# A change to a kernel

A Trainium2 kernel in raw Bass. Each change is traced through the code before it is run; then its result is given, and at the end why.

## The reference

~~~python
import numpy as np
import jax
import jax.numpy as jnp
def _softmax(x, axis=-1):
    return jax.nn.softmax(x, axis=axis)
def _gelu(x):
    return jax.nn.gelu(x, approximate=True)
def _silu(x):
    return jax.nn.silu(x)
def _sigmoid(x):
    return jax.nn.sigmoid(x)
def _layernorm(x, axis=-1, eps=1e-5):
    m = jnp.mean(x, axis=axis, keepdims=True)
    v = jnp.var(x, axis=axis, keepdims=True)
    return (x - m) / jnp.sqrt(v + eps)
def _scatter_add(tgt, idx, src, axis=0):
    return tgt.at[idx].add(src)
def _segment_sum(src, seg, n):
    return jax.ops.segment_sum(src, seg, n)
kernel_name = 'mk_adj_resnorm_d1_adj_64_16c427'
def setup_inputs(seed: int = 0):
    np.random.seed(seed)
    _w = jnp.asarray
    def _rec_inputs():
        import jax
        import jax.numpy as jnp
        _gk = jax.random.key(seed)
        x = -9.806e-05 + 1 * jax.random.normal(jax.random.fold_in(_gk, 1), (8192, 64), jnp.float32)
        _a = jax.random.bernoulli(jax.random.fold_in(_gk, 2), 0.00195312, (8192, 8192))
        _a = jnp.logical_or(_a, jnp.swapaxes(_a, -1, -2))
        _a = jnp.logical_or(_a, jnp.eye(8192, dtype=bool))
        _af = _a.astype(jnp.float32)
        adj = _af
        return x, adj
    x, adj = _rec_inputs()
    def _L0_gnn_setup():
        import jax, jax.numpy as jnp
        import numpy as np
        N, D_IN, D_OUT = (8192, 64, 64)
        MAX_NEIGH = 100
        DECAY = 0.5
        key = jax.random.key(seed)
        k1, k2, k3, k4 = jax.random.split(key, 4)
        stdv = 1.0 / np.sqrt(D_OUT)
        inputs = {'input': jax.random.normal(k1, (N, D_IN), dtype=jnp.float32), 'adj': jax.random.randint(k2, (N, N), 0, 2).astype(jnp.float32), 'weight': jax.random.uniform(k3, (D_IN, D_OUT), minval=-stdv, maxval=stdv, dtype=jnp.float32), 'bias': jax.random.uniform(k4, (D_OUT,), minval=-stdv, maxval=stdv, dtype=jnp.float32)}
        return inputs
    _L0_gnn_all = _L0_gnn_setup()
    _L0_gnn_in = {k: v for k, v in _L0_gnn_all.items() if k in ('weight', 'bias', )}
    del _L0_gnn_all
    return {
        "x": x,
        "adj": adj,
        "L0_gnn_weight": _L0_gnn_in["weight"],
        "L0_gnn_bias": _L0_gnn_in["bias"],
    }
def reference(x, adj, L0_gnn_weight, L0_gnn_bias):
    import jax
    import jax.numpy as jnp
    def _L0_gnn_ref(input, adj, weight, bias):
        import jax, jax.numpy as jnp
        import numpy as np
        N, D_IN, D_OUT = (8192, 64, 64)
        MAX_NEIGH = 100
        DECAY = 0.5
        support = input @ weight
        mask = (adj != 0).astype(support.dtype)
        rank = jnp.cumsum(mask, axis=1)
        deg = rank[:, -1:]
        k = jnp.minimum(deg, float(MAX_NEIGH))
        pos = rank - (deg - k)
        w = mask * jnp.where(pos > 0, DECAY ** (k - pos), 0.0)
        out = w @ support + bias
        return out
    x = _layernorm(x + _L0_gnn_ref(x, adj, L0_gnn_weight, L0_gnn_bias), axis=-1)
    return x
_drawn_inputs = setup_inputs
def setup_inputs(seed=0):
    import zlib
    import numpy as np
    out = dict(_drawn_inputs(seed))
    spreads = {}
    factors = {}
    for name, (base, spread) in spreads.items():
        noise = np.random.default_rng([zlib.crc32(name.encode()), seed]).standard_normal(out[name].shape)
        drawn = base * np.exp(spread * noise) if base else spread * noise
        out[name] = jnp.asarray(drawn.astype(out[name].dtype))
    for name, factor in factors.items():
        out[name] = (out[name] * factor).astype(out[name].dtype)
    return out
~~~

## The kernel

This version passes the check below.

~~~python
def bass_decayed_graph_layernorm(nc, x_columns, adj_blocks, weight, bias, out):
    from contextlib import ExitStack
    from concourse import mybir
    fp32, bf16, fp16 = mybir.dt.float32, mybir.dt.bfloat16, mybir.dt.float16
    u16, i32 = mybir.dt.uint16, mybir.dt.int32
    ALU = mybir.AluOpType
    ACT = mybir.ActivationFunctionType
    AX = mybir.AxisListType
    P = 128
    D, N = x_columns.shape
    GROUPS, BLOCKS, ROWS = adj_blocks.shape[1], adj_blocks.shape[3], adj_blocks.shape[4]
    CHAINS = 2
    CS = range(CHAINS)
    SLABS = N // (ROWS * CHAINS)
    PAIRS = N // P // 2
    STEPS = SLABS * PAIRS
    BANK = 512
    HALVES = ROWS // BANK
    TILES = ROWS // P
    HI, LO, OVER = 0, 1, 2
    UNITS = 4
    MASKS = 7
    X_BUFFERS = 2
    AHEAD = [6, 4, 2, 1]
    TWO = 2
    WINDOW = slice(96, 128)
    X_LOAD, X_MASK = 6, 12
    WTS = 4
    ADD_X, TURN = 2, (3, 4)
    NORM_FIRST, NORM_LAST = (6, 8), (8, 10)
    PARTS = 2
    assert PARTS * D == P
    MAX_NEIGH = 100
    OWN = 128
    START = 255
    SPENT = START - MAX_NEIGH
    ABSENT = OWN + SPENT
    ONE = (134 << 7) - 128
    SMALL = 127 - MAX_NEIGH
    TOP = 14
    BIAS, MANTISSA = 127, 23
    EPS = 1e-5
    HALF = N // 2
    PREP = BANK // D
    PREPS = N // P // PREP
    LEFT = 2 * PAIRS
    ADDED, TURNED, STATS, MOMENTS, VAR, CENTRED, SCALED = range(1, 8)
    NORM = SCALED
    CONSTS = 12
    LAST_ROW = 64 + P - 1 - 96
    with ExitStack() as ctx:
        def sb(name, shape, dt):
            return ctx.enter_context(nc.sbuf_tensor(name, shape, dt))
        def pb(name, shape, dt):
            return ctx.enter_context(nc.psum_tensor(name, shape, dt))
        def sem(name):
            return ctx.enter_context(nc.semaphore(name))
        adj_ring = [sb(f"adj_ring{r}", [P, BLOCKS, ROWS], fp32) for r in range(UNITS)]
        mask = [sb(f"mask{i}", [P, 2, CHAINS, ROWS], bf16) for i in range(MASKS)]
        left_adj = sb("left_adj", [P, ROWS], fp32)
        left = [sb(f"left{i}", [P, ROWS], bf16) for i in range(X_BUFFERS)]
        rows = [sb(f"rows{i}", [P, CHAINS, ROWS], bf16) for i in range(X_BUFFERS)]
        wts = [[sb(f"wts{c}_{i}", [P, ROWS], bf16) for i in range(WTS)] for c in CS]
        x_cols = sb("x_cols", [P, HALF], fp32)
        x_left = sb("x_left", [P, LEFT], fp32)
        w_sb = sb("w_sb", [P, D], fp32)
        largest = sb("largest", [P, PREPS + 1], fp32)
        largest_row = sb("largest_row", [P, 1], fp32)
        exponent = sb("exponent", [1, 4], fp32)
        scales = sb("scales", [P, 3], fp32)
        ident = sb("ident", [P, P], fp32)
        ones_f = sb("ones_f", [1, P], fp32)
        but_last = sb("but_last", [1, P], fp32)
        shift = sb("shift", [P, 1], fp32)
        first = sb("first", [P, ROWS], bf16)
        support = sb("support", [P, PAIRS, 2, PARTS, D], fp16)
        sup_left = sb("sup_left", [P, PARTS, D], fp16)
        count_hi = sb("count_hi", [P, P], bf16)
        count_lo = sb("count_lo", [P, P], bf16)
        count_all = sb("count_all", [P, P], bf16)
        count_left = [sb(f"count_left{c}", [P, P], bf16) for c in CS]
        count_rows = sb("count_rows", [P, P], bf16)
        bias_sb = sb("bias_sb", [P, 1], fp32)
        sums = [sb(f"sums{c}", [P, ROWS], fp32) for c in CS]
        sup_first = sums[CHAINS - 1][:, 0:PREP * D]
        y = [sb(f"y{c}", [P, TILES, D], fp32) for c in CS]
        halves = [sb(f"halves{c}", [P, TILES, 6], fp32) for c in CS]
        moments = [sb(f"moments{c}", [P, TILES, 2], fp32) for c in CS]
        var = [sb(f"var{c}", [P, TILES], fp32) for c in CS]
        inv = [sb(f"inv{c}", [P, TILES], fp32) for c in CS]
        minus_half = sb("minus_half", [P, TILES], fp32)
        result = [sb(f"result{c}", [P, TILES, D], fp32) for c in CS]
        count = [pb(f"count{c}", [P, ROWS], fp32) for c in CS]
        acc = [pb(f"acc{c}", [P, ROWS], fp32) for c in CS]
        prep_bank = [t[:, h * BANK:(h + 1) * BANK] for t in count + acc for h in range(HALVES)]
        turned, spread_scales = count[0][0:1, 0:P], count[0][:, P:P + 3]
        left_bank = count[0][0:LEFT, 2 * P:2 * P + D]
        prep_steps = [(quarter, b) for first in (0, 1) for b in (LO, HI) for quarter in (first, first + 2)]
        def of_step(s, part):
            quarter, b = prep_steps[s]
            return support[:, quarter * PREP:(quarter + 1) * PREP, b, part, :]
        def unscaled(s):
            return (prep_bank[s] if s else sup_first).rearrange("p (t d) -> p t d", d=D)
        def up_scale(s):
            return scales[:, 2:3]
        const_steps = sem("const_steps")
        consts_made = sem("consts_made")
        w_loaded = sem("w_loaded")
        cols_loaded = [sem(f"cols_loaded{h}") for h in range(2)]
        bias_loaded = sem("bias_loaded")
        x_left_made = sem("x_left_made")
        sup_summed = sem("sup_summed")
        left_summed = sem("left_summed")
        first_copied = sem("first_copied")
        scale_steps = sem("scale_steps")
        largest_found = sem("largest_found")
        turned_made = sem("turned_made")
        scales_spread = sem("scales_spread")
        scales_made = sem("scales_made")
        sup_upper = sem("sup_upper")
        sup_lower = sem("sup_lower")
        adj_loaded = [sem(f"adj_loaded{r}") for r in range(UNITS)]
        left_loaded = sem("left_loaded")
        mask_ready = [sem(f"mask_ready{c}") for c in CS]
        left_ready = sem("left_ready")
        carried = [sem(f"carried{c}") for c in CS]
        row_saved = [sem(f"row_saved{i}") for i in range(MASKS)]
        counted = [sem(f"counted{c}") for c in CS]
        wts_ready = [sem(f"wts_ready{c}") for c in CS]
        summed = [sem(f"summed{c}") for c in CS]
        sums_copied = [sem(f"sums_copied{c}") for c in CS]
        freed = [sem(f"freed{c}") for c in CS]
        turns_made = [sem(f"turns_made{c}") for c in CS]
        norm_steps = [sem(f"norm_steps{c}") for c in CS]
        inverted = [sem(f"inverted{c}") for c in CS]
        stored = [sem(f"stored{c}") for c in CS]
        stored_last = [sem(f"stored_last{c}") for c in CS]
        evictions = []
        for i in range(STEPS):
            evictions += [(LO, i), (HI, i)]
            if i > 0 and i % PAIRS == 0:
                evictions.append((OVER, i // PAIRS - 1))
        evictions.append((OVER, SLABS - 1))
        number = {what: e for e, what in enumerate(evictions)}
        def turning(e):
            b, i = evictions[e]
            return i % PAIRS if b == LO and i >= PAIRS and i % PAIRS in TURN else None
        def chains_of(e):
            return [c for c in CS if TURN[c] != turning(e)] + [c for c in CS if TURN[c] == turning(e)]
        carries = []
        for i in range(STEPS):
            carries.append(i)
            if i > 0 and i % PAIRS == 0:
                carries.append((OVER, i // PAIRS - 1))
        carries.append((OVER, SLABS - 1))
        carry_number = {what: k for k, what in enumerate(carries)}
        units = [(c, i, TWO) for i in range(0, STEPS - TWO, TWO) for c in CS]
        units += [(c, i, 1) for i in range(STEPS - TWO, STEPS) for c in CS]
        unit_of = {(c, i + k): (u, k) for u, (c, i, pairs) in enumerate(units) for k in range(pairs)}
        def compared_by(i):
            return min(STEPS, i + AHEAD[min(i // PAIRS, SLABS - 1)])
        def x_of(slab, c):
            part, first = divmod((c * SLABS + slab) * ROWS, HALF)
            return slice(part * D, (part + 1) * D), slice(first, first + ROWS)
        of_groups = adj_blocks.rearrange("s g p b r -> (s g) p b r")
        block = ctx.enter_context(nc.Block())
        @block.sync
        def _(sp):
            def load(u):
                c, i, pairs = units[u]
                if u >= UNITS:
                    c_before, i_before, pairs_before = units[u - UNITS]
                    sp.wait_ge(mask_ready[c_before], i_before + pairs_before)
                g, k = divmod(i, TWO)
                sp.dma_start(adj_ring[u % UNITS][:, 0:2 * pairs, :],
                             of_groups[c * SLABS * GROUPS + g, :, 2 * k:2 * (k + pairs), :])\
                  .then_inc(adj_loaded[u % UNITS], 16)
            def load_left(slab):
                if slab > 0:
                    sp.wait_ge(left_ready, slab)
                for c in CS:
                    for k in range(2):
                        for b, p in ((HI, P - 1), (LO, 0)):
                            sp.dma_start(left_adj[4 * c + 2 * k + b::8, :],
                                         adj_blocks[c * SLABS + slab, :, p, 2 * k + b, :])\
                              .then_inc(left_loaded, 16)
            for h in range(2):
                sp.dma_start(w_sb[h * D:(h + 1) * D, :], weight).then_inc(w_loaded, 16)
            sp.dma_start(x_cols[0:D, :], x_columns[:, 0:HALF]).then_inc(cols_loaded[0], 16)
            for u in range(UNITS):
                load(u)
            sp.dma_start(bias_sb[D:P, :], bias.rearrange("(d a) -> d a", a=1))\
              .then_inc(bias_loaded, 16)
            for u in range(UNITS, len(units)):
                load(u)
                if u % PAIRS == X_LOAD:
                    load_left(u // PAIRS)
            for c in CS:
                sp.wait_ge(norm_steps[c], SLABS * NORM)
                sp.dma_start(out[c * SLABS + SLABS - 1, :, :, :], result[c][:, :, :])\
                  .then_inc(stored_last[c], 16)
            for c in CS:
                sp.wait_ge(stored[c], (SLABS - 1) * 16)
                sp.wait_ge(stored_last[c], 16)
        @block.gpsimd
        def _(pool):
            def step(made):
                made.then_inc(const_steps, 1)
            for t in [count_hi, count_lo] + count_left:
                step(pool.memset(t[:, :], 0.0))
            step(pool.memset(count_all[:, :], -1.0))
            step(pool.memset(ident[:, :], 0.0))
            step(pool.memset(x_left[:, :], 0.0))
            step(pool.memset(but_last[:, :], 1.0))
            step(pool.memset(shift[:, :], -float(OWN * ABSENT)))
            step(pool.memset(first[:, :], 0.0))
            pool.wait_ge(const_steps, 10)
            for t, later in ((count_hi, 0), (count_lo, 1)):
                step(pool.affine_select(out=t[:, :], in_=t[:, :], compare_op=ALU.is_ge, fill=-1.0,
                                        base=later, pattern=[[1, P]], channel_multiplier=-1))
            pool.wait_ge(const_steps, 12)
            for t, later in ((count_hi, 0), (count_lo, 1)):
                step(pool.affine_select(out=t[:, :], in_=t[:, :], compare_op=ALU.not_equal,
                                        fill=float(OWN), base=-later, pattern=[[-1, P]],
                                        channel_multiplier=1))
            pool.wait_ge(const_steps, 14)
            pool.memset(count_hi[:, P - 1:P], 0.0).then_inc(consts_made, 1)
            pool.memset(count_lo[:, P - 1:P], -1.0 / OWN).then_inc(consts_made, 1)
            pool.memset(count_all[:, P - 1:P], -1.0 / OWN).then_inc(consts_made, 1)
            pool.memset(but_last[0:1, P - 1:P], 0.0).then_inc(consts_made, 1)
            pool.affine_select(out=ident[:, :], in_=ident[:, :], compare_op=ALU.not_equal, fill=1.0,
                               base=0, pattern=[[-1, P]], channel_multiplier=1).then_inc(consts_made, 1)
            pool.memset(ones_f[:, :], 1.0).then_inc(consts_made, 1)
            pool.memset(minus_half[:, :], -0.5).then_inc(consts_made, 1)
            pool.memset(bias_sb[0:D, :], 0.0).then_inc(consts_made, 1)
            pool.memset(sup_left[:, :, :], 0.0).then_inc(consts_made, 1)
            pool.memset(largest[:, PREPS:PREPS + 1], 0.0).then_inc(consts_made, 1)
            pool.affine_select(out=shift[:, :], in_=shift[:, :], compare_op=ALU.not_equal, fill=float(ONE),
                               base=1 - P, pattern=[[0, 1]], channel_multiplier=1).then_inc(consts_made, 1)
            pool.affine_select(out=first[:, :], in_=first[:, :], compare_op=ALU.not_equal, fill=float(START),
                               base=1 - P, pattern=[[0, ROWS]], channel_multiplier=1).then_inc(consts_made, 1)
            pool.wait_ge(consts_made, CONSTS)
            for h in range(2):
                pool.wait_ge(cols_loaded[h], 16)
                if h > 0:
                    pool.wait_ge(x_left_made, h)
                pool.tensor_copy(x_left[h * D:(h + 1) * D, h * PAIRS:(h + 1) * PAIRS]
                                 .rearrange("d (k a) -> d k a", a=2),
                                 x_cols[h * D:(h + 1) * D, :]
                                 .rearrange("d (k a) -> d k a", a=2 * P)[:, :, ::2 * P - 1])\
                    .then_inc(x_left_made, 1)
            pool.wait_ge(x_left_made, 2)
            step(pool.memset(count_rows[:, :], 0.0))
            steps = 15
            pool.wait_ge(const_steps, steps)
            def fill(at, value, base, pattern):
                step(pool.affine_select(out=at, in_=at, compare_op=ALU.not_equal, fill=value,
                                        base=base, pattern=pattern, channel_multiplier=1))
            def by_block(t, a):
                return t[:, 0:LEFT].rearrange("p (k a) -> p k a", a=a)
            for c in CS:
                own = by_block(count_left[c], 4)
                fill(own, OWN + 1.0, 5 - P - 4 * c, [[8, GROUPS], [1, 4]])
                steps += 1
                pool.wait_ge(const_steps, steps)
                fill(own[:, 1:GROUPS, 0], 1.0, 8 - P - 4 * c, [[8, GROUPS - 1]])
                steps += 1
                pool.wait_ge(const_steps, steps)
                fill(own[:, :, 2], 1.0, 6 - P - 4 * c, [[8, GROUPS]])
                steps += 1
                pool.wait_ge(const_steps, steps)
            by_pair = by_block(count_rows, 2)
            for at, value, base, pattern in ((by_pair[:, :, 1], -1.0, 1 - PAIRS, [[1, PAIRS]]),
                                             (by_pair[:, 1:PAIRS, 0], -1.0, 1 - PAIRS, [[1, PAIRS - 1]]),
                                             (by_pair[:, 0:1, 0], 1.0, -LAST_ROW, [[0, 1]])):
                fill(at, value, base, pattern)
                steps += 1
                pool.wait_ge(const_steps, steps)
            for t in rows:
                pool.memset(t[:, :, :], 0.0).then_inc(consts_made, 1)
            pool.wait_ge(consts_made, CONSTS + X_BUFFERS)
            def invert(slab, c):
                pool.wait_ge(norm_steps[c], slab * NORM + VAR)
                pool.tensor_tensor(inv[c][:, :], var[c][:, :], minus_half[:, :], ALU.pow)\
                    .then_inc(inverted[c], 1)
            def store(slab, c):
                pool.wait_ge(norm_steps[c], slab * NORM + SCALED)
                pool.dma_start(out[c * SLABS + slab, :, :, :], result[c][:, :, :])\
                    .then_inc(stored[c], 16)
            def save_row(i):
                slab, n = divmod(i, PAIRS)
                if n == 0 and slab >= X_BUFFERS:
                    for c in CS:
                        pool.wait_ge(counted[c], number[OVER, slab - X_BUFFERS] + 1)
                for c in CS:
                    pool.wait_ge(carried[c], carry_number[i] + 1)
                pool.dma_start(rows[slab % X_BUFFERS][n:n + 1, :, :],
                               mask[i % MASKS][P - 1:P, HI, :, :]).then_inc(row_saved[i % MASKS], 16)
            for i in range(STEPS):
                slab, n = divmod(i, PAIRS)
                save_row(i)
                for c in CS:
                    if slab > 0 and n == NORM_FIRST[c]:
                        invert(slab - 1, c)
                    if slab > 0 and n == NORM_LAST[c]:
                        store(slab - 1, c)
            for c in CS:
                invert(SLABS - 1, c)
        @block.scalar
        def _(act):
            act.dma_start(x_cols[D:P, :], x_columns[:, HALF:N]).then_inc(cols_loaded[1], 16)
            act.wait_ge(sup_summed, 1)
            act.activation(sup_first, prep_bank[0], ACT.Copy).then_inc(first_copied, 1)
            act.wait_ge(scales_made, 1)
            act.activation(of_step(0, 0), unscaled(0), ACT.Copy, scale=up_scale(0)).then_inc(sup_upper, 1)
            act.wait_ge(left_summed, 1)
            act.wait_ge(consts_made, CONSTS)
            act.activation(sup_left[0:LEFT, 0, :], left_bank, ACT.Copy, scale=scales[0:LEFT, 0:1])\
               .then_inc(sup_upper, 1)
            for s in range(1, PREPS):
                act.activation(of_step(s, 0), unscaled(s), ACT.Copy, scale=up_scale(s)).then_inc(sup_upper, 1)
            def weigh(e, c):
                b, i = evictions[e]
                act.wait_ge(counted[c], e + 1)
                if b == HI and i > 1 and i % PAIRS == 1:
                    act.wait_ge(freed[c], i // PAIRS)
                act.activation(wts[c][e % WTS][:, :].bitcast(u16), count[c][:, :], ACT.Relu,
                               bias=shift[:, 0:1], scale=float(OWN)).then_inc(wts_ready[c], 1)
            def copy_sums(slab, c):
                act.wait_ge(summed[c], slab + 1)
                if slab > 0:
                    act.wait_ge(turns_made[c], slab)
                else:
                    act.wait_ge(bias_loaded, 16)
                act.activation(sums[c][:, :], acc[c][:, :], ACT.Identity, bias=bias_sb[:, 0:1],
                               scale=scales[:, 1:2]).then_inc(sums_copied[c], 1)
            for e, (b, i) in enumerate(evictions):
                for c in chains_of(e):
                    weigh(e, c)
                if b == LO and i > 1 and i % PAIRS == 1:
                    for c in CS:
                        copy_sums(i // PAIRS - 1, c)
            for c in CS:
                copy_sums(SLABS - 1, c)
        @block.vector
        def _(dve):
            def compare(i, c):
                j, (u, k) = i % MASKS, unit_of[c, i]
                if i >= MASKS:
                    for d in CS:
                        dve.wait_ge(counted[d], number[HI, i - MASKS] + 1)
                    dve.wait_ge(row_saved[j], (i // MASKS) * 16)
                dve.wait_ge(adj_loaded[u % UNITS], (u // UNITS + 1) * 16)
                dve.tensor_scalar(mask[j][:, :, c, :], adj_ring[u % UNITS][:, 2 * k:2 * k + 2, :],
                                  0.0, None, ALU.not_equal).then_inc(mask_ready[c], 1)
            def compare_left(slab):
                dve.wait_ge(left_loaded, (slab + 1) * 128)
                if slab >= X_BUFFERS:
                    for c in CS:
                        dve.wait_ge(counted[c], number[OVER, slab - X_BUFFERS] + 1)
                dve.tensor_scalar(left[slab % X_BUFFERS][:, :], left_adj[:, :], 0.0, None,
                                  ALU.not_equal).then_inc(left_ready, 1)
            def carry(i, c):
                slab, n = divmod(i, PAIRS)
                rows_of_mask = mask[i % MASKS][WINDOW, HI, c, :]
                dve.wait_ge(mask_ready[c], i + 1)
                if n == 0:
                    dve.wait_ge(consts_made, CONSTS)
                    left_before = first[WINDOW, :]
                else:
                    e = number[LO, i - 1]
                    dve.wait_ge(wts_ready[c], e + 1)
                    left_before = wts[c][e % WTS][WINDOW, :]
                dve.tensor_tensor(rows_of_mask, rows_of_mask, left_before, ALU.subtract)\
                   .then_inc(carried[c], 1)
            def carry_last(slab, c):
                e = number[LO, (slab + 1) * PAIRS - 1]
                dve.wait_ge(wts_ready[c], e + 1)
                dve.wait_ge(consts_made, CONSTS + X_BUFFERS)
                dve.tensor_copy(rows[slab % X_BUFFERS][64:96, c, :], wts[c][e % WTS][WINDOW, :])\
                   .then_inc(carried[c], 1)
            def find_largest(s):
                dve.wait_ge(sup_summed, s + 1)
                if s == 0:
                    dve.wait_ge(first_copied, 1)
                dve.tensor_reduce(largest[:, s:s + 1], unscaled(s), AX.XY, ALU.max,
                                  apply_absolute_value=True).then_inc(scale_steps, 1)
            def find_largest_left():
                dve.wait_ge(left_summed, 1)
                dve.wait_ge(consts_made, CONSTS)
                dve.tensor_reduce(largest[0:LEFT, PREPS:PREPS + 1], left_bank, AX.X, ALU.max,
                                  apply_absolute_value=True).then_inc(scale_steps, 1)
            def find_scales():
                dve.wait_ge(scale_steps, PREPS + 1)
                dve.tensor_reduce(largest_row[:, :], largest[:, :], AX.X, ALU.max).then_inc(largest_found, 1)
                dve.wait_ge(turned_made, 1)
                dve.tensor_reduce(exponent[:, 0:1], turned, AX.X, ALU.max).then_inc(scale_steps, 1)
                dve.wait_ge(scale_steps, PREPS + 2)
                bits = exponent[:, :].bitcast(i32)
                dve.tensor_scalar(bits[:, 1:2], bits[:, 0:1], 255 << MANTISSA, None, ALU.bitwise_and)\
                   .then_inc(scale_steps, 1)
                dve.wait_ge(scale_steps, PREPS + 3)
                least = TOP << MANTISSA
                dve.tensor_scalar(bits[:, 3:4], bits[:, 1:2], float(least), float((SMALL - TOP) << MANTISSA),
                                  ALU.max, ALU.add).then_inc(scale_steps, 1)
                dve.wait_ge(scale_steps, PREPS + 4)
                dve.tensor_scalar(bits[:, 2:3], bits[:, 3:4], -1.0,
                                  float((2 * BIAS + SMALL) << MANTISSA), ALU.mult, ALU.add)\
                   .then_inc(scale_steps, 1)
                dve.wait_ge(scales_spread, 1)
                dve.tensor_copy(scales[:, :], spread_scales).then_inc(scales_made, 1)
            def lower(s):
                dve.wait_ge(sup_upper, s + 1 if s == 0 else s + 2)
                dve.scalar_tensor_tensor(out=of_step(s, 1), in0=unscaled(s), scalar=up_scale(s),
                                         in1=of_step(s, 0), op0=ALU.mult, op1=ALU.subtract)\
                   .then_inc(sup_lower, 1)
            def lower_left():
                dve.wait_ge(sup_upper, 2)
                dve.scalar_tensor_tensor(out=sup_left[0:LEFT, 1, :], in0=left_bank, scalar=scales[0:LEFT, 0:1],
                                         in1=sup_left[0:LEFT, 0, :], op0=ALU.mult, op1=ALU.subtract)\
                   .then_inc(sup_lower, 1)
            def add_x(slab, c):
                rows, cols = x_of(slab, c)
                dve.wait_ge(sums_copied[c], slab + 1)
                dve.tensor_tensor(sums[c][rows, :], sums[c][rows, :], x_cols[rows, cols], ALU.add)\
                   .then_inc(norm_steps[c], 1)
            def take_turned(slab, c):
                dve.wait_ge(turns_made[c], slab + 1)
                dve.tensor_reduce(y[c][:, :, :],
                                  count[c][:, :].rearrange("p (t s d) -> p t d s", s=PARTS, d=D), AX.X, ALU.add)\
                   .then_inc(norm_steps[c], 1)
            def norm_first(slab, c):
                dve.wait_ge(norm_steps[c], slab * NORM + TURNED)
                for t in range(TILES):
                    now = dve.bn_stats(halves[c][:, t, :], y[c][:, t, :])
                now.then_inc(norm_steps[c], 1)
                dve.wait_ge(norm_steps[c], slab * NORM + STATS)
                for t in range(TILES):
                    now = dve.bn_aggr(moments[c][:, t, :], halves[c][:, t, :])
                now.then_inc(norm_steps[c], 1)
                dve.wait_ge(norm_steps[c], slab * NORM + MOMENTS)
                dve.tensor_scalar(var[c][:, :], moments[c][:, :, 1], EPS, None, ALU.add)\
                   .then_inc(norm_steps[c], 1)
            def norm_last(slab, c):
                dve.wait_ge(norm_steps[c], slab * NORM + VAR)
                dve.tensor_tensor(y[c][:, :, :], y[c][:, :, :],
                                  moments[c][:, :, 0:1].broadcast_to([P, TILES, D]), ALU.subtract)\
                   .then_inc(norm_steps[c], 1)
                dve.wait_ge(norm_steps[c], slab * NORM + CENTRED)
                dve.wait_ge(inverted[c], slab + 1)
                if slab > 0:
                    dve.wait_ge(stored[c], slab * 16)
                dve.tensor_tensor(result[c][:, :, :], y[c][:, :, :],
                                  inv[c][:, :].rearrange("p (t a) -> p t a", a=1).broadcast_to([P, TILES, D]),
                                  ALU.mult).then_inc(norm_steps[c], 1)
            done = 0
            for s in range(PREPS):
                if s % 2 == 0:
                    compare(done // CHAINS, done % CHAINS)
                    done += 1
                find_largest(s)
            find_largest_left()
            find_scales()
            lower(0)
            lower_left()
            for s in range(1, PREPS):
                lower(s)
            while done < CHAINS * compared_by(0):
                compare(done // CHAINS, done % CHAINS)
                done += 1
            for i in range(STEPS):
                slab, n = divmod(i, PAIRS)
                for c in CS:
                    carry(i, c)
                    now = max(done, CHAINS * compared_by(i + 1)) if i + 1 < STEPS else done
                    upto = now if c == CHAINS - 1 else (done + now) // 2
                    while done < upto:
                        compare(done // CHAINS, done % CHAINS)
                        done += 1
                if n == X_MASK:
                    compare_left(slab)
                for c in CS:
                    if slab > 0 and n == 0:
                        carry_last(slab - 1, c)
                    if slab > 0 and n == ADD_X:
                        add_x(slab - 1, c)
                    if slab > 0 and n == TURN[c]:
                        take_turned(slab - 1, c)
                    if slab > 0 and n == NORM_FIRST[c]:
                        norm_first(slab - 1, c)
                    if slab > 0 and n == NORM_LAST[c]:
                        norm_last(slab - 1, c)
            for c in CS:
                carry_last(SLABS - 1, c)
            for c in CS:
                add_x(SLABS - 1, c)
            for c in CS:
                take_turned(SLABS - 1, c)
            for c in CS:
                norm_first(SLABS - 1, c)
            for c in CS:
                norm_last(SLABS - 1, c)
        @block.tensor
        def _(pe):
            mm = nc.tensor.matmul
            def halves_of(t):
                return [t[:, h * BANK:(h + 1) * BANK] for h in range(HALVES)]
            pe.wait_ge(w_loaded, 32)
            for h in range(2):
                pe.wait_ge(cols_loaded[h], 16)
            for s in range(0, PREPS, 2):
                for t in range(PREP):
                    for now in (s, s + 1):
                        quarter, b = prep_steps[now]
                        part, tile = divmod(N // P - 1 - 2 * (quarter * PREP + t) - b, HALF // P)
                        part = slice(part * D, (part + 1) * D)
                        from_column = tile * P + (1 if b == LO else 0)
                        last = mm(prep_bank[now][:, t * D:(t + 1) * D], x_cols[part, from_column:from_column + P],
                                  w_sb[part, :], start=True, stop=True)
                        if t == PREP - 1:
                            last.then_inc(sup_summed, 1)
            pe.wait_ge(x_left_made, 2)
            pe.wait_ge(first_copied, 1)
            pe.wait_ge(consts_made, CONSTS)
            mm(left_bank, x_left[:, :], w_sb[:, :], start=True, stop=True).then_inc(left_summed, 1)
            pe.wait_ge(largest_found, 1)
            nc.tensor.transpose(turned, largest_row[:, :], ident[:, :]).then_inc(turned_made, 1)
            pe.wait_ge(scale_steps, PREPS + 5)
            mm(spread_scales[:, 0:2], ones_f[:, :], exponent[:, 2:4], start=True, stop=True)
            mm(spread_scales[:, 2:3], but_last[:, :], exponent[:, 2:3], start=True, stop=True)\
                .then_inc(scales_spread, 1)
            def count_pair(i, c, b):
                m = mask[i % MASKS]
                counts = halves_of(count[c])
                if b == LO:
                    pe.wait_ge(mask_ready[c], i + 1)
                    for h in range(HALVES):
                        mm(counts[h], count_lo[:, :], m[:, LO, c, h * BANK:(h + 1) * BANK],
                           start=True, stop=False)
                    pe.wait_ge(carried[c], carry_number[i] + 1)
                for h in range(HALVES):
                    now = mm(counts[h], (count_all if b == LO else count_hi)[:, :],
                             m[:, HI, c, h * BANK:(h + 1) * BANK], start=b == HI, stop=True)
                now.then_inc(counted[c], 1)
            def count_left_over(slab, c):
                pe.wait_ge(left_ready, slab + 1)
                pe.wait_ge(carried[c], carry_number[OVER, slab] + 1)
                if c == 0:
                    for k in range(MASKS):
                        pe.wait_ge(row_saved[k], len(range(k, (slab + 1) * PAIRS, MASKS)) * 16)
                counts = halves_of(count[c])
                for h in range(HALVES):
                    mm(counts[h], count_left[c][:, :], left[slab % X_BUFFERS][:, h * BANK:(h + 1) * BANK],
                       start=True, stop=False)
                    now = mm(counts[h], count_rows[:, :], rows[slab % X_BUFFERS][:, c, h * BANK:(h + 1) * BANK],
                             start=False, stop=True)
                now.then_inc(counted[c], 1)
            def add_up(e, c):
                b, i = evictions[e]
                slab, n = (i, PAIRS) if b == OVER else divmod(i, PAIRS)
                if e == 0:
                    pe.wait_ge(sup_lower, PREPS + 1)
                first, last = b == LO and n == 0, b == OVER
                if first and slab > 0:
                    pe.wait_ge(sums_copied[c], slab)
                sup = sup_left[:, :, :] if b == OVER else support[:, n, b, :, :]
                sums_of = halves_of(acc[c])
                for h in range(HALVES):
                    now = mm(sums_of[h], sup.rearrange("p s d -> p (s d)"),
                             wts[c][e % WTS][:, h * BANK:(h + 1) * BANK],
                             start=first, stop=last, skip_group_check=True)
                if last:
                    now.then_inc(summed[c], 1)
                if first and slab > 0:
                    now.then_inc(freed[c], 1)
            def turn_sums(slab, c):
                pe.wait_ge(norm_steps[c], slab * NORM + ADDED)
                for t in range(TILES):
                    now = nc.tensor.transpose(count[c][:, t * P:(t + 1) * P], sums[c][:, t * P:(t + 1) * P],
                                              ident[:, :])
                now.then_inc(turns_made[c], 1)
            def added_after(e):
                b, i = evictions[e]
                if b == OVER:
                    return [] if i < SLABS - 1 else [e - 1]
                if i < PAIRS:
                    return [e - 1] if e > 0 else []
                slab, n = divmod(i, PAIRS)
                if (b, n) == (HI, 0):
                    return []
                if (b, n) == (HI, 1):
                    return [number[LO, i - 1], number[HI, i - 1], number[LO, i]]
                return [e - 1]
            pe.wait_ge(sup_lower, 5)
            for e, (b, i) in enumerate(evictions):
                slab, n = divmod(i, PAIRS)
                for c in CS:
                    if TURN[c] == turning(e):
                        pe.wait_ge(wts_ready[c], e)
                        turn_sums(slab - 1, c)
                for c in chains_of(e):
                    if e > 0:
                        pe.wait_ge(wts_ready[c], e)
                    if TURN[c] == turning(e):
                        pe.wait_ge(norm_steps[c], (slab - 1) * NORM + TURNED)
                    if b == OVER:
                        count_left_over(i, c)
                    else:
                        count_pair(i, c, b)
                    for k in added_after(e):
                        add_up(k, c)
            last = len(evictions) - 1
            for c in CS:
                pe.wait_ge(wts_ready[c], last + 1)
                add_up(last, c)
            for c in CS:
                turn_sums(SLABS - 1, c)
def kernel(**inputs):
    import concourse.bacc as bacc
    import numpy as np
    from concourse import mybir
    from concourse.bass_utils import run_bass_kernel_spmd
    P, GROUP, ROWS = 128, 4, 1024
    x, adj = np.asarray(inputs["x"]), np.asarray(inputs["adj"])
    n = x.shape[0]
    adj_blocks = adj.T.reshape(n // (P * GROUP), GROUP, P, n // ROWS, ROWS)[::-1, ::-1].transpose(3, 0, 2, 1, 4)
    laid_out = {
        "x_columns": x.T,
        "adj_blocks": adj_blocks,
        "weight": np.asarray(inputs["L0_gnn_weight"]),
        "bias": np.asarray(inputs["L0_gnn_bias"]),
    }
    nc = bacc.Bacc("TRN2", target_bir_lowering=False, num_devices=1)
    arrays, args = {}, []
    for name, a in laid_out.items():
        a = np.ascontiguousarray(a)
        arrays[f"in_{name}"] = a
        args.append(nc.dram_tensor(f"in_{name}", a.shape, mybir.dt.from_np(a.dtype), kind="ExternalInput").ap())
    out_shape = (n // ROWS, P, ROWS // P, x.shape[1])
    args.append(nc.dram_tensor("out_0", out_shape, mybir.dt.float32, kind="ExternalOutput").ap())
    bass_decayed_graph_layernorm(nc, *args)
    out = run_bass_kernel_spmd(nc, [arrays], core_ids=[0]).results[0]["out_0"]
    return np.ascontiguousarray(out.transpose(0, 2, 1, 3)).reshape(x.shape)
~~~

## The check

Each version is built for the chip and then run in the instruction-level simulator with its race detector on. The run must end, and the outputs must be finite and agree with the reference within bounds. A version can fail by a data race, a semaphore race, a deadlock, NaN or inf, wrong values, a read of memory that it has not written, or a refusal by the build. The simulator fills memory that was never written with NaN and refuses most reads of bytes that still belong to an earlier tile.

## Change 1, to the kernel above

~~~diff
--- before.py
+++ after.py
@@ -18,13 +18,13 @@
     HALVES = ROWS // BANK
     TILES = ROWS // P
     HI, LO, OVER = 0, 1, 2
-    UNITS = 4
+    UNITS = 8
     MASKS = 7
     X_BUFFERS = 2
     AHEAD = [6, 4, 2, 1]
     TWO = 2
     WINDOW = slice(96, 128)
-    X_LOAD, X_MASK = 6, 12
+    X_LOAD, X_MASK = 12, 12
     WTS = 4
     ADD_X, TURN = 2, (3, 4)
     NORM_FIRST, NORM_LAST = (6, 8), (8, 10)
@@ -55,7 +55,7 @@
             return ctx.enter_context(nc.psum_tensor(name, shape, dt))
         def sem(name):
             return ctx.enter_context(nc.semaphore(name))
-        adj_ring = [sb(f"adj_ring{r}", [P, BLOCKS, ROWS], fp32) for r in range(UNITS)]
+        adj_ring = [sb(f"adj_ring{r}", [P, BLOCKS // TWO, ROWS], fp32) for r in range(UNITS)]
         mask = [sb(f"mask{i}", [P, 2, CHAINS, ROWS], bf16) for i in range(MASKS)]
         left_adj = sb("left_adj", [P, ROWS], fp32)
         left = [sb(f"left{i}", [P, ROWS], bf16) for i in range(X_BUFFERS)]
@@ -154,9 +154,7 @@
                 carries.append((OVER, i // PAIRS - 1))
         carries.append((OVER, SLABS - 1))
         carry_number = {what: k for k, what in enumerate(carries)}
-        units = [(c, i, TWO) for i in range(0, STEPS - TWO, TWO) for c in CS]
-        units += [(c, i, 1) for i in range(STEPS - TWO, STEPS) for c in CS]
-        unit_of = {(c, i + k): (u, k) for u, (c, i, pairs) in enumerate(units) for k in range(pairs)}
+        units = [(c, i) for i in range(STEPS) for c in CS]
         def compared_by(i):
             return min(STEPS, i + AHEAD[min(i // PAIRS, SLABS - 1)])
         def x_of(slab, c):
@@ -167,13 +165,13 @@
         @block.sync
         def _(sp):
             def load(u):
-                c, i, pairs = units[u]
+                c, i = units[u]
                 if u >= UNITS:
-                    c_before, i_before, pairs_before = units[u - UNITS]
-                    sp.wait_ge(mask_ready[c_before], i_before + pairs_before)
+                    c_before, i_before = units[u - UNITS]
+                    sp.wait_ge(mask_ready[c_before], i_before + 1)
                 g, k = divmod(i, TWO)
-                sp.dma_start(adj_ring[u % UNITS][:, 0:2 * pairs, :],
-                             of_groups[c * SLABS * GROUPS + g, :, 2 * k:2 * (k + pairs), :])\
+                sp.dma_start(adj_ring[u % UNITS][:, :, :],
+                             of_groups[c * SLABS * GROUPS + g, :, 2 * k:2 * k + 2, :])\
                   .then_inc(adj_loaded[u % UNITS], 16)
             def load_left(slab):
                 if slab > 0:
@@ -193,8 +191,8 @@
               .then_inc(bias_loaded, 16)
             for u in range(UNITS, len(units)):
                 load(u)
-                if u % PAIRS == X_LOAD:
-                    load_left(u // PAIRS)
+                if u % (CHAINS * PAIRS) == X_LOAD:
+                    load_left(u // (CHAINS * PAIRS))
             for c in CS:
                 sp.wait_ge(norm_steps[c], SLABS * NORM)
                 sp.dma_start(out[c * SLABS + SLABS - 1, :, :, :], result[c][:, :, :])\
@@ -345,13 +343,13 @@
         @block.vector
         def _(dve):
             def compare(i, c):
-                j, (u, k) = i % MASKS, unit_of[c, i]
+                j, u = i % MASKS, i * CHAINS + c
                 if i >= MASKS:
                     for d in CS:
                         dve.wait_ge(counted[d], number[HI, i - MASKS] + 1)
                     dve.wait_ge(row_saved[j], (i // MASKS) * 16)
                 dve.wait_ge(adj_loaded[u % UNITS], (u // UNITS + 1) * 16)
-                dve.tensor_scalar(mask[j][:, :, c, :], adj_ring[u % UNITS][:, 2 * k:2 * k + 2, :],
+                dve.tensor_scalar(mask[j][:, :, c, :], adj_ring[u % UNITS][:, :, :],
                                   0.0, None, ALU.not_equal).then_inc(mask_ready[c], 1)
             def compare_left(slab):
                 dve.wait_ge(left_loaded, (slab + 1) * 128)
~~~

### Trace

1. The diff, hunk by hunk.
- Constants: `UNITS` 4 to 8 (slots of `adj_ring`, semaphores `adj_loaded`), `X_LOAD` 6 to 12.
- `adj_ring`: each slot goes from `[P, BLOCKS, ROWS]` to `[P, BLOCKS // TWO, ROWS]`.
- `units` holds `(c, i)` only, and `unit_of` is gone.
- `load(u)`: new wait value, whole-slot destination, source `2 * k:2 * k + 2`.
- SP loop: `load_left` goes by `u % (CHAINS * PAIRS)`.
- `compare`: `u = i * CHAINS + c`, and the whole slot is read.

2. Sizes. N = 8192, ROWS = 1024, CHAINS = 2, so SLABS = 4, PAIRS = 32, STEPS = 128, GROUPS = 16, BLOCKS = 4. The ring before took 4 slots of 4 × 1024 × 4 B = 64 KiB per partition. The ring after takes 8 slots of 2 × 1024 × 4 B = 64 KiB. The SBUF total does not move. There are four more semaphores. The printed list stays well below a hundred, against the 256 per core that the Trainium skill states in its overview.

3. Numbering. `[(c, i) for i in range(STEPS) for c in CS]` gives u = 0 (0,0), u = 1 (1,0), u = 2 (0,1), and so on to u = 255 (1,127). `compare(i, c)` computes i * 2 + c: (0,0) is 0, (1,64) is 129, (1,127) is 255. Here the pairs are written as (c, i). The list and the formula agree at the first, middle and last entries.

4. Source block of each unit. Does each pair still get its own blocks? `g, k = divmod(i, TWO)`: i = 0 gives g = 0, blocks 0:2; i = 1 gives g = 0, blocks 2:4. i = 65 gives g = 32, blocks 2:4. i = 127 gives g = 63, blocks 2:4. The first index is c * 64 + g, at most 127, and `(s g)` has 8 × 16 = 128 entries. Before, pair 1 of a unit was read at slot blocks `2 * k:2 * k + 2` with k = 1, which had come from source blocks 2:4. The same data reaches the same mask, and no index leaves its bounds.

5. Shapes. The DMA destination is `[128, 2, 1024]`, and the source slice is `[128, 2, 1024]`. The compare reads `[128, 2, 1024]` and writes `mask[j][:, :, c, :]`, also `[128, 2, 1024]`. Every byte that compare reads in a slot is written by that slot's load. The transfer is a plain fp32 copy with 128 partitions outermost and a contiguous last dimension. It stays far below the limit of 65,535 descriptors per engine. The vector operation keeps its dtypes, and both operands remain in SBUF.

6. Reuse of a slot. Can load(8) overwrite slot 0 before its compare has ended? `units[0]` is (0,0), so SP waits `mask_ready[0] >= 1`, the increment that completes compare(0,0). For u = 9 the wait is `mask_ready[1] >= 1`. For u = 136 (c 0, i 68), the previous user is u = 128 (0,64), waiting for 65. For u = 255 the previous user is 247 (1,123), waiting for 124. Compares of one chain run in increasing i and each adds 1, so value i + 1 means that compare(i, c) is complete. The overwrite is ordered.

7. Semaphore counts. Slot 0 serves u = 0, 8, 16 and onward. `compare` waits `(u // UNITS + 1) * 16`: 16, 32, 48, and for u = 248 it is 512. Could a later load's partial increments meet an earlier wait? The Trainium skill on DMA engines warns that two DMAs in flight sharing a semaphore can do that. Here load(u) is issued only after compare of u - 8, and that compare had waited for the full count of load(u - 8). One load at most is in flight per slot semaphore, so each threshold has one meaning. The same chain orders the two DMA writes into the slot.

8. `load_left` placement. A slab has 64 units now, so u % 64 == 12 hits u = 12, 76, 140 and 204, with slabs 0, 1, 2 and 3. The loop starts at u = 8, so 12 is not skipped. These are pairs 6, 38, 70 and 102, each called once. Before, u = 6, 38, 70 and 102 sat at those same pairs. Eight DMAs of 16 make 128 per slab, as `(slab + 1) * 128` expects. `load_left(slab)` waits `left_ready >= slab`, which closes the overwrite of `left_adj` and the sharing of `left_loaded`.

9. Deadlock at the start. The preparation compares (0,0), (1,0), (0,1) and (1,1), which are units 0 to 3, all among the first eight loads with no wait. The `while` loop then goes to 12 compares, units 4 to 11. Units 8 to 11 wait on the compares of units 0 to 3, already issued earlier on the Vector queue and depending on nothing later. The wait inside `load(u)` itself is only for the compare of u - 8, which always precedes the compare of u.

10. Deadlock around `load_left`. Could SP stop there while Vector needs a load behind it? For slab 1 SP stands after load(76) and waits `left_ready >= 1`, made at i = 12. By the time Vector reaches `compare_left(0)` at i = 12, `compared_by(13)` = 19, so it has used units up to 37. Those loads come before load(76). `compare_left(0)` itself needs the DMAs after load(12), and load(12) needs only compare(2,0). For slab 3 SP waits for `left_ready >= 3`, made at i = 76, where compares reach at most i = 78 (AHEAD 2). Those are units up to 157, ahead of load(204). No cycle forms.

11. Remaining users. `TWO` remains defined for the ring shape and divmod. Neither `unit_of` nor a three-field unpack of `units` survives in the printed code. `bias_loaded` is issued after eight unconditional loads, and only `copy_sums` waits on it. The mask ring, `row_saved`, `counted` and all PSUM work keep their lines. Their waits do not count ring units.

12. Weighing. The riskiest new access is the DMA into an eight-deep slot while its compare may still read. It closes with `sp.wait_ge(mask_ready[c_before], i_before + 1)`, together with the full-count wait on `adj_loaded[u % UNITS]`. The block indices, counts and extra-row loads agree at first, middle and last trips. The forecast is a pass.

Verdict before the run: it passes the check (chance of passing: 96 in 100).

### Result

The version passed the check. It also gave the right result on a Trainium2 chip.

## Why change 1 passed

A near version deadlocked:

~~~text
DeadlockException: Deadlock detected!
simulate(): machine quiescent with 26 timeline(s) still parked — deadlock:
  core 0 I-1226: parked on SemWait { wait: SyncWait { sync_type: semaphore, id: 138, ant_name: Some("counted0"), wait_mode: sem_ge_imm, wait_value: Some(27), wait_reg: None }, receive_overhead_ns: 8 }
  core 0 I-141: parked on SemWait { wait: SyncWait { sync_type: semaphore, id: 126, ant_name: Some("mask_ready0"), wait_mode: sem_ge_imm, wait_value: Some(20), wait_reg: None }, receive_overhead_ns: 0 }
[cut]
~~~

From that version to this one:

~~~diff
--- before.py
+++ after.py
@@ -25,5 +25,5 @@
     TWO = 2
     WINDOW = slice(96, 128)
-    X_LOAD, X_MASK = 6, 12
+    X_LOAD, X_MASK = 12, 12
     WTS = 4
     ADD_X, TURN = 2, (3, 4)
~~~

The fragile place is the first extra-row load. With `UNITS = 8`, SP's conditional loop is `for u in range(UNITS, len(units))`, so u = 6 is never tested. `X_LOAD = 12` makes `u % (CHAINS * PAIRS) == X_LOAD` hit u = 12, 76, 140 and 204, hence slabs 0 to 3.

With 6, the near version's first hit is u = 70, slab 1, so `load_left(0)` is never issued. Vector, at i = 12, enters `compare_left(0)` and waits for `left_loaded` to reach 128. By then it has compared pairs 0 to 18, so `mask_ready0` is 19.

The printed waits fit. The wait for `mask_ready0` 20 is likely SP before load(46), whose slot was last used by unit 38, (0,19). SP is thus parked even before u = 70. The wait for `counted0` 27 is likely ScalarE's `weigh` of e = 26, (LO, 13), which needs a carry that Vector never reaches.

The rest of the ring holds by `sp.wait_ge(mask_ready[c_before], i_before + 1)`: a slot is refilled only after its compare. The deciding rule comes from the code: a wait needs its increments issued.

The trace in hindsight. Step 8 decided it: "The loop starts at u = 8, so 12 is not skipped", with one call for each of four slabs. That is the very fault of the near version. Steps 6 and 7 close slot reuse and the shared semaphore; steps 9 and 10 close the deadlock question for the start and for slabs 1 and 3. Slab 2 was not traced there; it waits on `left_ready` 2, made at i = 44, where compares reach pair 48, units up to 97, ahead of load(140). The simulator pass settles the ring and load order in that run; the chip run gave the right result too.

To carry over. When a ring's depth also sets where a loop starts, and an extra load fires at a fixed index in that loop, list the indices hit and check that the first one is not below the loop's start.
